# Start-up of the conditioned transformer block: per-quarter input loads and statistics, split weight and conditioning-row preparation, and filler rows of the score operands loaded from DRAM

A Trainium2 kernel in raw Bass, reviewed for correctness before it was run.

## The reference

~~~python
import numpy as np
import jax
import jax.numpy as jnp
def _softmax(x, axis=-1):
    return jax.nn.softmax(x, axis=axis)
def _gelu(x):
    return jax.nn.gelu(x, approximate=True)
def _silu(x):
    return jax.nn.silu(x)
def _sigmoid(x):
    return jax.nn.sigmoid(x)
def _layernorm(x, axis=-1, eps=1e-05):
    m = jnp.mean(x, axis=axis, keepdims=True)
    v = jnp.var(x, axis=axis, keepdims=True)
    return (x - m) / jnp.sqrt(v + eps)
def _scatter_add(tgt, idx, src, axis=0):
    return tgt.at[idx].add(src)
def _segment_sum(src, seg, n):
    return jax.ops.segment_sum(src, seg, n)
kernel_name = 'mk_cond_seq_d1_seqx_r8_bbfb42'
def setup_inputs(seed: int=0):
    np.random.seed(seed)
    _w = jnp.asarray
    def _rec_inputs():
        import jax
        import jax.numpy as jnp
        _rk = jax.random.key(seed)
        x = 1.648e-05 + 1 * jax.random.normal(jax.random.fold_in(_rk, 1), (16, 128, 144), jnp.float32)
        _lenS = 128 - jax.random.randint(jax.random.fold_in(_rk, 7), (16,), 0, max(1, 128 // 4) + 1, jnp.int32)
        _lenS2 = 128 - jax.random.randint(jax.random.fold_in(_rk, 8), (16,), 0, max(1, 128 // 4) + 1, jnp.int32)
        cond_1152 = 0.00914911 + 1.00357 * jax.random.normal(jax.random.fold_in(_rk, 11), (16, 144), jnp.float32)
        return (x, cond_1152)
    x, cond_1152 = _rec_inputs()
    def _L0_cond_setup():
        import jax, jax.numpy as jnp
        import numpy as np
        B, N, D = (8, 128, 144)
        H = 16
        HD = D // H
        HID = 4 * D
        EPS = 1e-06
        def _ln(x):
            mu = jnp.mean(x, axis=-1, keepdims=True)
            var = jnp.mean(jnp.square(x - mu), axis=-1, keepdims=True)
            return (x - mu) * jax.lax.rsqrt(var + EPS)
        def _modulate(x, shift, scale):
            return x * (1.0 + scale[:, None, :]) + shift[:, None, :]
        def _attn(x, w_qkv, b_qkv, w_proj, b_proj):
            b, n, d = x.shape
            qkv = (x @ w_qkv + b_qkv).reshape(b, n, 3, H, HD)
            q = qkv[:, :, 0].transpose(0, 2, 1, 3)
            k = qkv[:, :, 1].transpose(0, 2, 1, 3)
            v = qkv[:, :, 2].transpose(0, 2, 1, 3)
            scores = jnp.einsum('bhnd,bhmd->bhnm', q, k) * HD ** (-0.5)
            attn = jax.nn.softmax(scores, axis=-1)
            out = jnp.einsum('bhnm,bhmd->bhnd', attn, v)
            out = out.transpose(0, 2, 1, 3).reshape(b, n, d)
            return out @ w_proj + b_proj
        key = jax.random.key(seed)
        ks = jax.random.split(key, 12)
        s = 0.02
        return {'x': jax.random.normal(ks[0], (B, N, D), jnp.float32), 't_emb': jax.random.normal(ks[1], (B, D), jnp.float32), 'w_qkv': jax.random.normal(ks[2], (D, 3 * D), jnp.float32) * s, 'b_qkv': jax.random.normal(ks[3], (3 * D,), jnp.float32) * s, 'w_proj': jax.random.normal(ks[4], (D, D), jnp.float32) * s, 'b_proj': jax.random.normal(ks[5], (D,), jnp.float32) * s, 'w_fc1': jax.random.normal(ks[6], (D, HID), jnp.float32) * s, 'b_fc1': jax.random.normal(ks[7], (HID,), jnp.float32) * s, 'w_fc2': jax.random.normal(ks[8], (HID, D), jnp.float32) * s, 'b_fc2': jax.random.normal(ks[9], (D,), jnp.float32) * s, 'w_ada': jax.random.normal(ks[10], (D, 6 * D), jnp.float32) * s, 'b_ada': jax.random.normal(ks[11], (6 * D,), jnp.float32) * s}
    _L0_cond_all = _L0_cond_setup()
    _L0_cond_in = {k: v for k, v in _L0_cond_all.items() if k in ('w_qkv', 'b_qkv', 'w_proj', 'b_proj', 'w_fc1', 'b_fc1', 'w_fc2', 'b_fc2', 'w_ada', 'b_ada')}
    del _L0_cond_all
    return {'x': x, 'cond_1152': cond_1152, 'L0_cond_w_qkv': _L0_cond_in['w_qkv'], 'L0_cond_b_qkv': _L0_cond_in['b_qkv'], 'L0_cond_w_proj': _L0_cond_in['w_proj'], 'L0_cond_b_proj': _L0_cond_in['b_proj'], 'L0_cond_w_fc1': _L0_cond_in['w_fc1'], 'L0_cond_b_fc1': _L0_cond_in['b_fc1'], 'L0_cond_w_fc2': _L0_cond_in['w_fc2'], 'L0_cond_b_fc2': _L0_cond_in['b_fc2'], 'L0_cond_w_ada': _L0_cond_in['w_ada'], 'L0_cond_b_ada': _L0_cond_in['b_ada']}
def reference(x, cond_1152, L0_cond_w_qkv, L0_cond_b_qkv, L0_cond_w_proj, L0_cond_b_proj, L0_cond_w_fc1, L0_cond_b_fc1, L0_cond_w_fc2, L0_cond_b_fc2, L0_cond_w_ada, L0_cond_b_ada):
    import jax
    import jax.numpy as jnp
    def _L0_cond_ref(x, t_emb, w_qkv, b_qkv, w_proj, b_proj, w_fc1, b_fc1, w_fc2, b_fc2, w_ada, b_ada):
        import jax, jax.numpy as jnp
        import numpy as np
        B, N, D = (8, 128, 144)
        H = 16
        HD = D // H
        HID = 4 * D
        EPS = 1e-06
        def _ln(x):
            mu = jnp.mean(x, axis=-1, keepdims=True)
            var = jnp.mean(jnp.square(x - mu), axis=-1, keepdims=True)
            return (x - mu) * jax.lax.rsqrt(var + EPS)
        def _modulate(x, shift, scale):
            return x * (1.0 + scale[:, None, :]) + shift[:, None, :]
        def _attn(x, w_qkv, b_qkv, w_proj, b_proj):
            b, n, d = x.shape
            qkv = (x @ w_qkv + b_qkv).reshape(b, n, 3, H, HD)
            q = qkv[:, :, 0].transpose(0, 2, 1, 3)
            k = qkv[:, :, 1].transpose(0, 2, 1, 3)
            v = qkv[:, :, 2].transpose(0, 2, 1, 3)
            scores = jnp.einsum('bhnd,bhmd->bhnm', q, k) * HD ** (-0.5)
            attn = jax.nn.softmax(scores, axis=-1)
            out = jnp.einsum('bhnm,bhmd->bhnd', attn, v)
            out = out.transpose(0, 2, 1, 3).reshape(b, n, d)
            return out @ w_proj + b_proj
        ada = jax.nn.silu(t_emb) @ w_ada + b_ada
        shift_a, scale_a, gate_a, shift_f, scale_f, gate_f = jnp.split(ada, 6, axis=-1)
        x = x + gate_a[:, None, :] * _attn(_modulate(_ln(x), shift_a, scale_a), w_qkv, b_qkv, w_proj, b_proj)
        h = _modulate(_ln(x), shift_f, scale_f)
        h = jax.nn.gelu(h @ w_fc1 + b_fc1, approximate=True) @ w_fc2 + b_fc2
        return x + gate_f[:, None, :] * h
    x = _L0_cond_ref(x, cond_1152, L0_cond_w_qkv, L0_cond_b_qkv, L0_cond_w_proj, L0_cond_b_proj, L0_cond_w_fc1, L0_cond_b_fc1, L0_cond_w_fc2, L0_cond_b_fc2, L0_cond_w_ada, L0_cond_b_ada)
    return x
_drawn_inputs = setup_inputs
def setup_inputs(seed=0):
    import zlib
    import numpy as np
    out = dict(_drawn_inputs(seed))
    spreads = {}
    factors = {'cond_1152': 6.282,
     'L0_cond_w_qkv': 8.0,
     'L0_cond_b_qkv': 8.0,
     'L0_cond_w_proj': 8.0,
     'L0_cond_b_proj': 64.0,
     'L0_cond_w_fc1': 6.696,
     'L0_cond_b_fc1': 62.879,
     'L0_cond_w_fc2': 6.605,
     'L0_cond_b_fc2': 64.0,
     'L0_cond_w_ada': 5.884,
     'L0_cond_b_ada': 8.0}
    for name, (base, spread) in spreads.items():
        noise = np.random.default_rng([zlib.crc32(name.encode()), seed]).standard_normal(out[name].shape)
        drawn = base * np.exp(spread * noise) if base else spread * noise
        out[name] = jnp.asarray(drawn.astype(out[name].dtype))
    for name, factor in factors.items():
        out[name] = (out[name] * factor).astype(out[name].dtype)
    return out
~~~

## The kernel before

This version passed the check below.

Parts that the change does not touch are left out, as marked.

~~~python
from contextlib import ExitStack
import numpy as np
import concourse.bass as bass
from concourse import mybir
F32 = mybir.dt.float32
BF16 = mybir.dt.bfloat16
ACT = mybir.ActivationFunctionType
ALU = mybir.AluOpType
AX = mybir.AxisListType
B, N, D, H = 16, 128, 144, 16
HD = D // H
HID = 4 * D
P = 128
EPS = 1e-6
SCALE = float(HD) ** -0.5
LEFT = D - P
PARTS = 3
SPLIT_ROWS = 6 * LEFT
LROWS = SPLIT_ROWS + PARTS
GB = 2
GT = GB * N
GROUPS = B // GB
QKC = 3
QKR = 2 * D // QKC
PROD_ROWS = PARTS * PARTS * HD
MAX_ROW = 96
SROWS = MAX_ROW + PARTS
QUADS = H // 4
VW = HD + 1
SLOTS = 4
HCH = [(0, 128), (128, 128), (256, 128), (384, 96), (480, 96)]
NCH = len(HCH)
WCOLS = 3 * D + D + HID
C_V, C_P, C_F = 2 * D, 3 * D, 4 * D
BF16_ONES = float(np.array([0x3F803F80], np.uint32).view(np.float32)[0])
SPARE = 128
def build(nc, x, cond, w_all, w_fc2, w_ada, masks, out):
    ctx = ExitStack()
    with ctx:
        def sb(name, shape, dt=F32):
            return ctx.enter_context(nc.sbuf_tensor(name, shape, dt))
        def sem(name):
            return ctx.enter_context(nc.semaphore(name))
        bank = [ctx.enter_context(nc.psum_tensor(f"bank{i}", [P, 512], F32)) for i in range(8)]
        parts_d = nc.dram_tensor("parts_d", [B, PARTS + 2, HD, 2, H, N], BF16, kind="Internal").ap()
        left_d = nc.dram_tensor("left_d", [B, 4 * LEFT], F32, kind="Internal").ap()
        gate_d = nc.dram_tensor("gate_d", [B, 2 * D], F32, kind="Internal").ap()
# ... lines 48 to 105 left out
        atl = sb("atl", [LROWS, N], BF16)
        pr = sb("pr", [P, D])
        hg = sb("hg", [P, 2, NCH, GT])
        fr = sb("fr", [P, 2, GB, D])
        yo = sb("yo", [P, 2, GB, D])
        passed = sem("passed")
        cond_in, wa_in, wm_in, wrest_in, wl_in, w2_in, x_in = (sem(n) for n in (
            "cond_in", "wa_in", "wm_in", "wrest_in", "wl_in", "w2_in", "x_in"))
        consts, ident_zero, cleared, set_by_dve = sem("consts"), sem("ident_zero"), sem("cleared"), sem("set_by_dve")
        silu_exp, silu_step, silu_ready = sem("silu_exp"), sem("silu_step"), sem("silu_ready")
        ct_turned, ct_copied, ada_done, mod_ready = sem("ct_turned"), sem("ct_copied"), sem("ada_done"), sem("mod_ready")
        rows_ready, rows_out, bl_in, gates_in = sem("rows_ready"), sem("rows_out"), sem("bl_in"), sem("gates_in")
        wl_step, wl_ready = sem("wl_step"), sem("wl_ready")
        stat_step, mv_ready, ve_ready, rs_ready = sem("stat_step"), sem("mv_ready"), sem("ve_ready"), sem("rs_ready")
        xn_ready = [sem("xn_ready0"), sem("xn_ready2")]
        left_step = [sem("left_step0"), sem("left_step2")]
        left_ready = [sem("left_ready0"), sem("left_ready2")]
        xt_done = [sem("xt_done0"), sem("xt_done2")]
# ... lines 124 to 157 left out
        def _(sp):
            for s in (*parts_out, *y_out):
                sp.sem_inc(s, SPARE)
            sp.dma_start(cs[:, :], cond).then_inc(cond_in, 16)
            sp.dma_start(wa[:, :], w_ada[0:P, :]).then_inc(wa_in, 16)
            sp.dma_start(wal[:, :], w_ada[P:D + 1, :]).then_inc(wa_in, 16)
            for q in range(4):
                sp.dma_start(xs[:, 4 * q:4 * q + 4, :], x_tok[:, 4 * q:4 * q + 4, :]).then_inc(x_in, 16)
            sp.dma_start(msk[:, :], masks).then_inc(wl_in, 16)
            lrows, brow = w_all[P:D, :], w_all[D:D + 1, :]
            sp.dma_start(wlf[0:SPLIT_ROWS, :], bass.AP(tensor=lrows.tensor, offset=lrows.offset,
                         ap=[[0, 6], [WCOLS, LEFT], [1, WCOLS]])).then_inc(wl_in, 16)
            sp.dma_start(wlf[SPLIT_ROWS:LROWS, :], bass.AP(tensor=brow.tensor, offset=brow.offset,
                         ap=[[0, PARTS], [1, WCOLS]])).then_inc(wl_in, 16)
            sp.dma_start(wm[:, 0:C_P], w_all[0:P, 0:C_P]).then_inc(wm_in, 16)
            sp.wait_ge(rows_ready, 6)
            sp.dma_start(left_d, left_r[:, :]).then_inc(rows_out, 16)
            sp.dma_start(gate_d, gate_r[:, :]).then_inc(rows_out, 16)
            sp.wait_ge(rows_out, 32)
            sp.dma_start(bl[:, :, :], bass.AP(tensor=left_d.tensor, offset=left_d.offset,
                         ap=[[0, P], [1, B * 4 * LEFT]])).then_inc(bl_in, 16)
            sp.dma_start(wm[:, C_P:WCOLS], w_all[0:P, C_P:WCOLS]).then_inc(wrest_in, 16)
            sp.dma_start(gates[:, :, :], bass.AP(tensor=gate_d.tensor, offset=gate_d.offset,
                         ap=[[0, P], [1, B * 2 * D]])).then_inc(gates_in, 16)
            sp.dma_start(w2[:, 0:3, :], w_fc2[0:3 * P, :].rearrange("(c p) n -> p c n", p=P)).then_inc(w2_in, 16)
            sp.dma_start(w2[0:96, 3, :], w_fc2[HCH[3][0]:HCH[4][0], :]).then_inc(w2_in, 16)
            sp.dma_start(w2[0:97, 4, :], w_fc2[HCH[4][0]:HID + 1, :]).then_inc(w2_in, 16)
            def parts_store(g, p):
                sp.wait_ge(lo_ready, QKC * (g + 1) + SPARE)
                for b in range(GB):
                    dst = parts_d[bass.ds(g * GB + b, 1)].rearrange("o l (c e) a h t -> (e a h) (o l c) t", c=QKC)
                    src = qkp[:, p, :, :, b * N:(b + 1) * N].rearrange("p l c t -> p (l c) t")
                    sp.dma_start(dst[:, 0:PARTS * QKC], src).then_inc(parts_out[p], 16)
                    sp.dma_start(dst[:, PARTS * QKC:(PARTS + 2) * QKC], src[:, 0:2 * QKC]).then_inc(parts_out[p], 16)
            with sp.Fori(0, GROUPS // 2) as i:
                for p in range(2):
                    parts_store(2 * i + p, p)
            def qk_load(b, slot):
# ... lines 196 to 198 left out
                for tile, a, rot in ((kt, k, 0), (qt, q, block_of)):
                    src = bass.AP(tensor=a.tensor, offset=a.offset, ap=[[row, PARTS * HD], [rot, PARTS], [1, H * N]])
                    sp.dma_start(tile[0:PROD_ROWS, slot, :], src).then_inc(qk_in[slot], 16)
            def v_load(b, slot):
                sp.dma_start(vt[:, slot], v_all[:, bass.ds(b, 1)].rearrange("p o h w -> p (o h) w")).then_inc(v_in[slot], 16)
            def max_load(b, slot):
                sp.wait_ge(nmt_copied, b + 1)
                sp.dma_start(qt[MAX_ROW:SROWS, slot, :], nmt[:, :]).then_inc(max_in, 16)
            for p in range(2):
                sp.wait_ge(parts_out[p], SPARE + 64 * GROUPS // 2)
            sp.wait_ge(cleared, 2)
            for b in range(3):
                qk_load(b, b)
            sp.wait_ge(v_copied, SPARE + GROUPS)
            for b in range(2):
                v_load(b, b)
            max_load(0, 0)
# ... lines 216 to 227 left out
            with sp.Fori(0, GROUPS // 2) as i:
                for p in range(2):
                    g = 2 * i + p
                    sp.wait_ge(y_ready, GB * (g + 1) + SPARE)
                    sp.dma_start(out_tok[:, bass.ds(g * GB, GB), :], yo[:, p]).then_inc(y_out[p], 16)
            for p in range(2):
                sp.wait_ge(y_out[p], SPARE + 16 * GROUPS // 2)
        @block.gpsimd
        def _(pool):
            for s in (x1_ready, y_ready):
                pool.sem_inc(s, SPARE)
            nc.gpsimd.memset(ident[:, :], 0.0).then_inc(ident_zero, 1)
            nc.gpsimd.memset(ident_b[:, :], 0.0).then_inc(ident_zero, 1)
            pool.wait_ge(ident_zero, 2)
            for m in (ident, ident_b):
                nc.gpsimd.affine_select(out=m[:, :], in_=m[:, :], compare_op=ALU.not_equal, fill=1.0, base=0,
                                        pattern=[[-1, P]], channel_multiplier=1).then_inc(consts, 1)
            nc.gpsimd.memset(mhalf[:, :], -0.5).then_inc(ones_set, 1)
            nc.gpsimd.memset(zeros[:, :], 0.0).then_inc(ones_set, 1)
            nc.gpsimd.memset(epsilon[:, :], EPS).then_inc(ones_set, 1)
            nc.gpsimd.memset(lt[:, :, :, SPLIT_ROWS:LROWS], 1.0).then_inc(ones_set, 1)
            nc.gpsimd.memset(alt[:, SPLIT_ROWS:LROWS], 1.0).then_inc(ones_set, 1)
            nc.gpsimd.memset(v_all[:, :, :, HD:VW], 1.0).then_inc(ones_set, 1)
            pool.wait_ge(ones_set, 6)
            nc.gpsimd.memset(kt[64:MAX_ROW, :, :].bitcast(F32), 0.0).then_inc(cleared, 1)
            nc.gpsimd.memset(qt[64:MAX_ROW, :, :].bitcast(F32), 0.0).then_inc(cleared, 1)
            pool.wait_ge(cleared, 2)
            pool.wait_ge(mv_ready, B)
            nc.gpsimd.tensor_scalar(ve[:, :], mv[:, :, 1], EPS, None, ALU.add).then_inc(ve_ready, 1)
            pool.wait_ge(ve_ready, 1)
            pool.wait_ge(ones_set, 6)
            nc.gpsimd.tensor_tensor(rs[:, :], ve[:, :], mhalf[:, :], ALU.pow).then_inc(rs_ready, 1)
            def left_parts(ph, g, p):
                step = left_step[ph]
                shift, scale = 2 * ph * LEFT, (2 * ph + 1) * LEFT
                sh = bl[:, bass.ds(g * GB, GB), shift:shift + LEFT]
                L = lt[:, p, :, 0:SPLIT_ROWS].rearrange("p b (r w) -> p b r w", w=LEFT)
                a1 = L[:, :, 0]
                def times(v, r):
                    return v[:, :, None, :].to_broadcast([P, GB, r, LEFT])
                pool.wait_ge(xn_ready[ph], g + 1)
                nc.gpsimd.tensor_tensor(lm[:, :, :], xn[:, p, :, P:D], bl[:, bass.ds(g * GB, GB), scale:scale + LEFT],
                                        ALU.mult).then_inc(step, 1)
                pool.wait_ge(step, 4 * g + 1)
                nc.gpsimd.tensor_tensor(lv[:, :, :], lm[:, :, :], sh, ALU.add).then_inc(step, 1)
                nc.gpsimd.tensor_tensor(L[:, :, 0:3], times(lm, 3), times(sh, 3), ALU.add).then_inc(step, 1)
                pool.wait_ge(step, 4 * g + 3)
                nc.gpsimd.tensor_tensor(lr[:, :, :], lv[:, :, :], a1, ALU.subtract).then_inc(step, 1)
                nc.gpsimd.tensor_tensor(L[:, :, 3:5], times(lv, 2), times(a1, 2), ALU.subtract).then_inc(left_ready[ph], 1)
                pool.wait_ge(step, 4 * g + 4)
                pool.wait_ge(left_ready[ph], 2 * g + 1)
                nc.gpsimd.tensor_tensor(L[:, :, 5], lr[:, :, :], L[:, :, 3], ALU.subtract).then_inc(left_ready[ph], 1)
            pool.wait_ge(bl_in, 16)
            left_parts(0, 0, 0)
            left_parts(0, 1, 1)
            def pool_phase0(g, p):
                pool.wait_ge(xt_done[0], g + 1)
                left_parts(0, g + 2, p)
            with pool.Fori(0, GROUPS // 2 - 1) as i:
                for p in range(2):
                    pool_phase0(2 * i + p, p)
            def alt_parts(v, n):
                pool.wait_ge(at_ready, n + 1 + SPARE)
                pool.wait_ge(att_done, 2 * n + SPARE)
                la = alt[:, 0:SPLIT_ROWS].rearrange("p (r w) -> p r w", w=LEFT)
                nc.gpsimd.tensor_tensor(la[:, 0:3], v[:, None, :].to_broadcast([P, 3, LEFT]),
                                        zeros[:, None, :].to_broadcast([P, 3, LEFT]), ALU.add).then_inc(alt_step, 1)
                pool.wait_ge(alt_step, 2 * n + 1)
                nc.gpsimd.tensor_tensor(alr[:, :], v, la[:, 0], ALU.subtract).then_inc(alt_step, 1)
                nc.gpsimd.tensor_tensor(la[:, 3:5], v[:, None, :].to_broadcast([P, 2, LEFT]),
                                        la[:, 0:1].to_broadcast([P, 2, LEFT]), ALU.subtract).then_inc(alt_ready, 1)
                pool.wait_ge(alt_step, 2 * n + 2)
                pool.wait_ge(alt_ready, 2 * n + 1)
                nc.gpsimd.tensor_tensor(la[:, 5], alr[:, :], la[:, 3], ALU.subtract).then_inc(alt_ready, 1)
            def residual(n):
                pool.wait_ge(pr_ready, n + 1 + SPARE)
                nc.gpsimd.tensor_tensor(x1[:, bass.ds(n, 1)].rearrange("p o d -> p (o d)"), pr[:, :],
                                        xs[:, bass.ds(n, 1)].rearrange("p o d -> p (o d)"), ALU.add).then_inc(x1_ready, 1)
            def pool_attention(u, k, it):
                if isinstance(u, int) and u == 0:
# ... lines 308 to 313 left out
            def rstd2(g, p):
                pool.wait_ge(mv2_ready, GB * (g + 1))
                nc.gpsimd.tensor_tensor(ve2[:, p], mv2[:, p, :, 1], epsilon[:, :], ALU.add).then_inc(ve2_ready, 1)
                pool.wait_ge(ve2_ready, g + 1)
                nc.gpsimd.tensor_tensor(rs2[:, p], ve2[:, p], mhalf[:, 0:GB], ALU.pow).then_inc(rs2_ready, 1)
            def residual2(it, p):
                g = 2 * it + p
                for b in range(GB):
                    pool.wait_ge(fr_ready, GB * g + b + 1 + SPARE)
                    pool.wait_ge(y_out[p], 16 * it + SPARE)
                    nc.gpsimd.tensor_tensor(yo[:, p, b], fr[:, p, b],
                                            x1[:, bass.ds(g * GB + b, 1)].rearrange("p o d -> p (o d)"),
                                            ALU.add).then_inc(y_ready, 1)
            for g in range(2):
                rstd2(g, g)
                left_parts(1, g, g)
            with pool.Fori(0, GROUPS // 2 - 1) as i:
                for p in range(2):
                    g = 2 * i + p
                    rstd2(g + 2, p)
                    pool.wait_ge(xt_done[1], g + 1)
                    left_parts(1, g + 2, p)
                    residual2(i, p)
            for p in range(2):
                residual2(GROUPS // 2 - 1, p)
        @block.scalar
        def _(act):
            for s in (v_copied, ex_ready, ot_copied, att_copied, g_ready):
                act.sem_inc(s, SPARE)
            act.wait_ge(cond_in, 16)
            nc.scalar.activation(ce[:, :], cs[:, :], ACT.Exp, scale=-1.0).then_inc(silu_exp, 1)
            act.wait_ge(ada_done, 1)
            for q in range(4):
                nc.scalar.activation(mod[:, q, :], bank[2][:, q * B:(q + 1) * B], ACT.Copy, bias=float(q % 2))\
                    .then_inc(mod_ready, 1)
            def modulate(ph, g, p):
                act.wait_ge(xt_done[ph], g + 1)
                for b in range(GB):
                    s = bass.ds(g * GB + b, 1)
                    ins = nc.scalar.activation(ht[:, p, b * N:(b + 1) * N], bank[0][:, b * N:(b + 1) * N], ACT.Identity,
                                               bias=mod[:, 2 * ph, s], scale=mod[:, 2 * ph + 1, s])
                    ins.then_inc(ht_ready[ph], 1)
            act.wait_ge(mod_ready, 4)
            modulate(0, 0, 0)
            def act_phase0(it, p, last):
                g = 2 * it + p
                if not last:
                    modulate(0, g + 1, 1 - p)
                act.wait_ge(parts_out[p], 64 * it + SPARE)
                for c in range(QKC):
                    act.wait_ge(qk_done, QKC * g + c + 1)
                    nc.scalar.activation(qkp[:, p, 0, c, :], bank[2 + c][0:QKR, 0:GT], ACT.Copy).then_inc(hi_ready, 1)
                act.wait_ge(v_done, g + 1)
                nc.scalar.activation(v_all[:, bass.ds(g * GB, GB), :, 0:HD].rearrange("p b h d -> p (b h) d"),
                                     bank[5][:, 0:GB * D].rearrange("p (k d) -> p k d", d=HD),
                                     ACT.Copy).then_inc(v_copied, 1)
                for c in range(QKC):
                    act.wait_ge(rest_ready, QKC * g + c + 1 + SPARE)
                    nc.scalar.activation(qkp[:, p, 1, c, :], qkr[:, p, c, :], ACT.Copy).then_inc(mid_ready, 1)
            with act.Fori(0, GROUPS // 2 - 1) as i:
# ... lines 374 to 377 left out
            def nmt_copy(b):
                act.wait_ge(nmt_done, b + 1)
                nc.scalar.activation(nmt[:, :], bank[6][0:PARTS * H, 2 * N:2 * N + N // 2].bitcast(BF16), ACT.Copy)\
                    .then_inc(nmt_copied, 1)
            nmt_copy(0)
            def att_copy(n):
                act.wait_ge(att_done, 2 * n + 1 + SPARE)
                act.wait_ge(proj_done, n + SPARE)
                nc.scalar.activation(att[:, :], bank[6][:, 0:N], ACT.Copy).then_inc(att_copied, 1)
# ... lines 387 to 389 left out
            def act_attention(u, k, it):
                for i in range(QUADS):
                    act.wait_ge(st_done, QUADS * u + i + 1 + SPARE)
                    act.wait_ge(pv_done, QUADS * (u - 1) + i + 1 + SPARE)
                    nc.scalar.activation(ex[:, i, :], bank[2 + i % 2][:, :], ACT.Exp, scale=SCALE).then_inc(ex_ready, 1)
                    if i == 1 and ahead(u, 1):
                        act.wait_ge(max_in, 16 * (u + 1))
                        nmt_copy(u + 1)
                if not (isinstance(u, int) and u == 0):
                    att_copy(u - 1)
                act.wait_ge(pv_done, QUADS * (u + 1) + SPARE)
                act.wait_ge(on_done, u + SPARE)
                nc.scalar.activation(ot[:, :], bank[4][:, :], ACT.Copy).then_inc(ot_copied, 1)
            units(act, act_attention)
            att_copy(B - 1)
            modulate(1, 0, 0)
            def act_mlp(g, p, last):
                for c, (_, m) in enumerate(HCH):
                    act.wait_ge(f1_done, NCH * g + c + 1)
                    act.wait_ge(f2_done, GB * (g - 1) + SPARE)
                    nc.scalar.activation(hg[0:m, p, c, :], bank[2 + c % 4][0:m, 0:GT], ACT.Gelu_apprx_tanh)\
                        .then_inc(g_ready, 1)
# ... lines 412 to 419 left out
        def _(dve):
            for s in (lo_ready, rest_ready, pr_ready, at_ready, fr_ready):
                dve.sem_inc(s, SPARE)
            nc.vector.memset(bank[4][:, :], 0.0).then_inc(set_by_dve, 1)
            nc.vector.memset(ctl[:, :], 1.0).then_inc(silu_step, 1)
            nc.vector.memset(hg[96:97, :, NCH - 1, :], 1.0).then_inc(set_by_dve, 1)
            nc.vector.memset(kt[MAX_ROW:SROWS, :, :].bitcast(F32), BF16_ONES).then_inc(set_by_dve, 1)
            dve.wait_ge(silu_exp, 1)
            nc.vector.tensor_scalar(cr[:, :], ce[:, :], 1.0, None, ALU.add).then_inc(silu_step, 1)
            dve.wait_ge(silu_step, 2)
            nc.vector.reciprocal(ce[:, :], cr[:, :]).then_inc(silu_step, 1)
            dve.wait_ge(silu_step, 3)
            nc.vector.tensor_tensor(cr[:, :], cs[:, :], ce[:, :], ALU.mult).then_inc(silu_ready, 1)
            dve.wait_ge(ct_turned, 1)
            nc.vector.tensor_copy(ct[:, :], bank[0][:, 0:B]).then_inc(ct_copied, 1)
            nc.vector.tensor_copy(ctl[0:LEFT, :], bank[0][0:LEFT, B:2 * B]).then_inc(ct_copied, 1)
            dve.wait_ge(ada_done, 2)
            for f in range(2):
                src = bank[6 + f]
                left = 2 * f * LEFT
                nc.vector.tensor_copy(left_r[:, left:left + LEFT], src[0:B, P:D]).then_inc(rows_ready, 1)
                nc.vector.tensor_scalar(left_r[:, left + LEFT:left + 2 * LEFT], src[0:B, D + P:2 * D], 1.0, None,
                                        ALU.add).then_inc(rows_ready, 1)
                nc.vector.tensor_copy(gate_r[:, f * D:(f + 1) * D], src[0:B, 2 * D:3 * D]).then_inc(rows_ready, 1)
            for b in range(B):
                if b % 4 == 0:
                    dve.wait_ge(x_in, 64)
                nc.vector.bn_stats(st[:, b, :], xs[:, b, :]).then_inc(stat_step, 1)
            for b in range(B):
                dve.wait_ge(stat_step, b + 1)
                nc.vector.bn_aggr(mv[:, b, :], st[:, b, :]).then_inc(mv_ready, 1)
            def weight_parts(n, lo, hi):
                c = slice(lo, hi)
                nc.vector.tensor_copy(wlb[:, c], wlf[:, c]).then_inc(wl_step, 1)
                dve.wait_ge(wl_step, 3 * n + 1)
                nc.vector.scalar_tensor_tensor(out=wlr[:, c], in0=wlb[:, c], scalar=msk[:, 0:1], in1=wlf[:, c],
                                               op0=ALU.mult, op1=ALU.add).then_inc(wl_step, 1)
                dve.wait_ge(wl_step, 3 * n + 2)
                nc.vector.tensor_copy(wlb[:, c], wlr[:, c]).then_inc(wl_step, 1)
                dve.wait_ge(wl_step, 3 * n + 3)
                nc.vector.scalar_tensor_tensor(out=wl[:, c], in0=wlb[:, c], scalar=msk[:, 1:2], in1=wlr[:, c],
                                               op0=ALU.mult, op1=ALU.add).then_inc(wl_ready, 1)
            def normalise(ph, g, p):
                for b in range(GB):
# ... lines 464 to 469 left out
            def left_copy(ph, g, p):
                dve.wait_ge(xt_done[ph], g + 1)
                nc.vector.tensor_copy(hl[:, p, :], bank[1][0:LROWS, 0:GT // 2].bitcast(BF16)).then_inc(hl_ready[ph], 1)
            dve.wait_ge(rs_ready, 1)
            normalise(0, 0, 0)
            normalise(0, 1, 1)
            dve.wait_ge(wl_in, 48)
            weight_parts(0, 0, C_P)
            weight_parts(1, C_P, WCOLS)
            left_copy(0, 0, 0)
            def dve_phase0(g, p, more, last):
                if more:
                    dve.wait_ge(xt_done[0], g + 1)
                    normalise(0, g + 2, p)
                if not last:
                    left_copy(0, g + 1, 1 - p)
                dve.wait_ge(lo_ready, QKC * (g - 1) + SPARE)
# ... lines 487 to 493 left out
                                            ALU.subtract).then_inc(lo_ready, 1)
            with dve.Fori(0, GROUPS // 2 - 1) as i:
                for p in range(2):
                    dve_phase0(2 * i + p, p, True, False)
            dve_phase0(GROUPS - 2, 0, False, False)
            dve_phase0(GROUPS - 1, 1, False, True)
            def negated_max(b, q, i):
                dve.wait_ge(s_done, QUADS * b + i + 1)
                nc.vector.tensor_reduce(nm[:, q, 4 * i:4 * i + 4], bank[i % 2][:, :].rearrange("p (h m) -> p h m", h=4),
                                        AX.X, ALU.max, negate=True).then_inc(max_ready, 1)
            def max_parts(b, q):
                dve.wait_ge(max_ready, QUADS * (b + 1))
                dve.wait_ge(nmt_done, b)
# ... lines 507 to 522 left out
            def dve_divide(n):
                dve.wait_ge(rd_ready, n + 1)
                dve.wait_ge(att_done, 2 * n + SPARE)
                nc.vector.tensor_tensor(at[:, :].rearrange("p (h d) -> p h d", h=H), heads[:, :, 0:HD],
                                        rd[:, :, None].to_broadcast([P, H, HD]), ALU.mult).then_inc(at_ready, 1)
            def gate(n):
                dve.wait_ge(proj_done, n + 1 + SPARE)
                dve.wait_ge(x1_ready, n + SPARE)
                nc.vector.tensor_tensor(pr[:, :], bank[7][:, 0:D], gates[:, bass.ds(n, 1), 0:D].rearrange("p o d -> p (o d)"),
                                        ALU.mult).then_inc(pr_ready, 1)
            dve.wait_ge(gates_in, 16)
            def dve_attention(u, k, it):
                tail = not (isinstance(u, int) and u == 0)
# ... lines 536 to 548 left out
            def statistics2(g, p):
# ... lines 550 to 555 left out
                for b in range(GB):
                    nc.vector.bn_aggr(mv2[:, p, b, :], st2[:, p, b, :]).then_inc(mv2_ready, 1)
            def gate2(g, p):
                for b in range(GB):
# ... lines 560 to 585 left out
        def _(pe):
            for s in (pv_done, st_done, on_done, att_done, proj_done, f2_done):
                pe.sem_inc(s, SPARE)
            pe.wait_ge(consts, 2)
            pe.wait_ge(silu_ready, 1)
            nc.tensor.transpose(bank[0][:, 0:B], cr[:, 0:P], ident[0:B, 0:B])
            nc.tensor.transpose(bank[0][0:LEFT, B:2 * B], cr[:, P:D], ident[0:B, 0:B]).then_inc(ct_turned, 1)
            pe.wait_ge(ct_copied, 2)
            pe.wait_ge(wa_in, 32)
            for n, q in enumerate((0, 1, 3, 4)):
                dst = bank[2][:, n * B:(n + 1) * B]
                nc.tensor.matmul(dst, wa[:, q * D:q * D + P], ct[:, :], start=True, stop=False)
                mm = nc.tensor.matmul(dst, wal[:, q * D:q * D + P], ctl[:, :], start=False, stop=True)
            mm.then_inc(ada_done, 1)
            for f in range(2):
                dst, c = bank[6 + f][0:B, 0:3 * D], slice(f * 3 * D, (f + 1) * 3 * D)
                nc.tensor.matmul(dst, ct[:, :], wa[:, c], start=True, stop=False)
                mm = nc.tensor.matmul(dst, ctl[:, :], wal[:, c], start=False, stop=True)
            mm.then_inc(ada_done, 1)
            def turn(ph, g, p):
                pe.wait_ge(xn_ready[ph], g + 1)
                for b in range(GB):
                    nc.tensor.transpose(bank[0][:, b * N:(b + 1) * N], xn[:, p, b, 0:P], ident[:, :])
                pe.wait_ge(left_ready[ph], 2 * (g + 1))
                parts = bank[1][0:LROWS, 0:GT // 2].bitcast(BF16)
                for b in range(GB):
                    mm = nc.tensor.transpose(parts[:, b * N:(b + 1) * N], lt[:, p, b, :], ident_b[:, :])
                mm.then_inc(xt_done[ph], 1)
            pe.wait_ge(ones_set, 6)
            turn(0, 0, 0)
            pe.wait_ge(wm_in, 16)
            pe.wait_ge(wl_ready, 2)
            pe.wait_ge(mod_ready, 4)
            pe.wait_ge(cleared, 2)
            pe.wait_ge(set_by_dve, 3)
            def pe_phase0(g, p, last):
                if not last:
                    pe.wait_ge(ht_ready[0], GB * (g + 1))
                    pe.wait_ge(hl_ready[0], g + 1)
                    turn(0, g + 1, 1 - p)
                else:
                    pe.wait_ge(ht_ready[0], GB * (g + 1))
                    pe.wait_ge(hl_ready[0], g + 1)
                for c in range(QKC):
# ... lines 630 to 632 left out
                    nc.tensor.matmul(dst, wm[:, w], ht[:, p, :], start=True, stop=False)
                    nc.tensor.matmul(dst, wl[:, w], hl[:, p, :], start=False, stop=True).then_inc(qk_done, 1)
                pe.wait_ge(v_copied, g + SPARE)
                for b in range(GB):
                    dst, t = bank[5][:, b * D:(b + 1) * D], slice(b * N, (b + 1) * N)
                    nc.tensor.matmul(dst, ht[:, p, t], wm[:, C_V:C_P], start=True, stop=False)
                    mm = nc.tensor.matmul(dst, hl[:, p, t], wl[:, C_V:C_P], start=False, stop=True)
                mm.then_inc(v_done, 1)
            with pe.Fori(0, GROUPS // 2 - 1) as i:
                for p in range(2):
# ... lines 643 to 645 left out
            def scores_q(b, slot, i):
                for j in range(4):
                    mm = nc.tensor.matmul(bank[i % 2][:, j * N:(j + 1) * N], qt[0:MAX_ROW, slot, head(i, j)],
                                          kt[0:MAX_ROW, slot, head(i, j)], start=True, stop=True)
                mm.then_inc(s_done, 1)
            def scores_k(slot, i):
                for j in range(4):
                    mm = nc.tensor.matmul(bank[2 + i % 2][:, j * N:(j + 1) * N], kt[0:SROWS, slot, head(i, j)],
                                          qt[0:SROWS, slot, head(i, j)], start=True, stop=True)
                mm.then_inc(st_done, 1)
            def values(slot, i):
                for j in range(4):
                    mm = nc.tensor.matmul(bank[4][32 * j:32 * j + VW, i * N:(i + 1) * N], vt[:, slot, 4 * i + j, :],
                                          ex[:, i, j * N:(j + 1) * N], start=True, stop=True)
                mm.then_inc(pv_done, 1)
            def turn_max():
                pe.sem_inc(passed, 1)
                nc.tensor.transpose(bank[6][0:PARTS * H, 2 * N:2 * N + N // 2].bitcast(BF16),
                                    nmp[:, :, :].rearrange("p l h -> p (l h)"), ident_b[:, :]).then_inc(nmt_done, 1)
            pe.wait_ge(cleared, 2)
            pe.wait_ge(set_by_dve, 3)
            for b in range(2):
                pe.wait_ge(qk_in[b], 32)
                for i in range(QUADS):
                    if b + i // 2 > 0:
                        pe.wait_ge(max_ready, QUADS * b + i - 1)
                    scores_q(b, b, i)
# ... lines 673 to 677 left out
            def turn_result(n):
                pe.wait_ge(ot_copied, n + 1 + SPARE)
                pe.wait_ge(at_ready, n + SPARE)
                for i in range(QUADS):
                    mm = nc.tensor.transpose(bank[5][:, i * N:(i + 1) * N], ot[:, i * N:(i + 1) * N], ident[:, :])
                mm.then_inc(on_done, 1)
            def turn_back(n):
                pe.wait_ge(at_ready, n + 1 + SPARE)
                nc.tensor.transpose(bank[6][:, 0:N], at[:, 0:P], ident[:, :]).then_inc(att_done, 1)
            def turn_back_parts(n):
                pe.wait_ge(alt_ready, 2 * (n + 1))
# ... lines 689 to 691 left out
            def project(n):
                pe.wait_ge(att_copied, 2 * (n + 1) + SPARE)
                nc.tensor.matmul(bank[7][:, 0:D], att[:, :], wm[:, C_P:C_F], start=True, stop=False)
                nc.tensor.matmul(bank[7][:, 0:D], atl[:, :], wl[:, C_P:C_F], start=False, stop=True).then_inc(proj_done, 1)
            def pe_attention(u, k, it):
                tail = not (isinstance(u, int) and u == 0)
# ... lines 698 to 717 left out
                if ahead(u, 2):
                    pe.wait_ge(qk_in[k2], 32 * (it + 1 + (k + 2) // SLOTS))
                queries(0)
                pe.wait_ge(v_in[k % SLOTS], 16 * (it + 1 + k // SLOTS))
                pe.wait_ge(ot_copied, u + SPARE)
                pv(0)
# ... lines 724 to 734 left out
                if tail:
                    turn_back_parts(u - 1)
                pv(3)
                if tail:
                    project(u - 1)
            pe.wait_ge(wrest_in, 16)
            units(pe, pe_attention)
            turn_result(B - 1)
            turn_back(B - 1)
            turn_back_parts(B - 1)
            project(B - 1)
            turn(1, 0, 0)
            pe.wait_ge(w2_in, 48)
            pe.wait_ge(pr_ready, B + SPARE)
            def pe_mlp(g, p, last):
                def hidden(c):
# ... lines 751 to 755 left out
                    nc.tensor.matmul(dst, wm[:, w], ht[:, p, :], start=True, stop=False)
                    nc.tensor.matmul(dst, wl[:, w], hl[:, p, :], start=False, stop=True).then_inc(f1_done, 1)
                pe.wait_ge(ht_ready[1], GB * (g + 1))
                pe.wait_ge(hl_ready[1], g + 1)
# ... lines 760 to 765 left out
                for b in range(GB):
                    pe.wait_ge(fr_ready, GB * (g - 1) + b + 1 + SPARE)
                    for c, (_, m) in enumerate(HCH):
# ... lines 769 to 771 left out
                        mm = nc.tensor.matmul(bank[6 + b][:, 0:D], hg[0:rows, p, c, b * N:(b + 1) * N],
                                              w2[0:rows, c, :], start=(c == 0), stop=(c == NCH - 1))
                    mm.then_inc(f2_done, 1)
            with pe.Fori(0, GROUPS // 2 - 1) as i:
                for p in range(2):
                    pe_mlp(2 * i + p, p, False)
            pe_mlp(GROUPS - 2, 0, False)
            pe_mlp(GROUPS - 1, 1, True)
def part_masks():
    part = np.array([n for m in range(PARTS) for n in range(PARTS - m) for _ in range(LEFT)] + list(range(PARTS)))
    return np.stack([-(part > 0).astype(np.float32), -(part > 1).astype(np.float32)], axis=1)
def kernel(x, cond_1152, L0_cond_w_qkv, L0_cond_b_qkv, L0_cond_w_proj, L0_cond_b_proj, L0_cond_w_fc1,
           L0_cond_b_fc1, L0_cond_w_fc2, L0_cond_b_fc2, L0_cond_w_ada, L0_cond_b_ada):
    from concourse import bacc
    from concourse.bass_utils import run_bass_kernel_spmd
    def with_bias(w, b):
        return np.concatenate([np.asarray(w), np.asarray(b)[None]], axis=0)
    qkv = with_bias(L0_cond_w_qkv, L0_cond_b_qkv)
# ... lines 790 to 792 left out
        "cond": np.asarray(cond_1152),
        "w_all": np.concatenate([qk, qkv[:, 2 * D:], with_bias(L0_cond_w_proj, L0_cond_b_proj),
                                 with_bias(L0_cond_w_fc1, L0_cond_b_fc1)], axis=1),
        "w_fc2": with_bias(L0_cond_w_fc2, L0_cond_b_fc2),
        "w_ada": with_bias(L0_cond_w_ada, L0_cond_b_ada),
        "masks": part_masks(),
    }
    arrays = {f"in_{k}": np.ascontiguousarray(a) for k, a in arrays.items()}
    nc = bacc.Bacc("TRN2", target_bir_lowering=False, num_devices=1)
    args = [nc.dram_tensor(k, a.shape, mybir.dt.from_np(a.dtype), kind="ExternalInput").ap() for k, a in arrays.items()]
    args.append(nc.dram_tensor("out_x", (B, N, D), F32, kind="ExternalOutput").ap())
    build(nc, *args)
    result = run_bass_kernel_spmd(nc, [arrays], core_ids=[0])
    return result.results[0]["out_x"]
~~~

## The change

The change shortens the path to the first projection matmul. Input tokens arrive in four quarters with their own semaphores, and layernorm statistics and reciprocal deviations are computed per quarter. The conditioning rows needed first get a small matmul of their own, while gate rows and the weight rows for the output projection and MLP are prepared later. The zero and one rows below the products in `kt` and `qt` now come by DMA from a host array instead of engine memsets.

~~~diff
--- before.py
+++ after.py
@@ -33,9 +33,9 @@
 WCOLS = 3 * D + D + HID
 C_V, C_P, C_F = 2 * D, 3 * D, 4 * D
 BF16_ONES = float(np.array([0x3F803F80], np.uint32).view(np.float32)[0])
 SPARE = 128
-def build(nc, x, cond, w_all, w_fc2, w_ada, masks, out):
+def build(nc, x, cond, w_all, w_fc2, w_ada, masks, fill, out):
     ctx = ExitStack()
     with ctx:
         def sb(name, shape, dt=F32):
             return ctx.enter_context(nc.sbuf_tensor(name, shape, dt))
@@ -108,14 +108,16 @@
         hg = sb("hg", [P, 2, NCH, GT])
         fr = sb("fr", [P, 2, GB, D])
         yo = sb("yo", [P, 2, GB, D])
         passed = sem("passed")
-        cond_in, wa_in, wm_in, wrest_in, wl_in, w2_in, x_in = (sem(n) for n in (
-            "cond_in", "wa_in", "wm_in", "wrest_in", "wl_in", "w2_in", "x_in"))
-        consts, ident_zero, cleared, set_by_dve = sem("consts"), sem("ident_zero"), sem("cleared"), sem("set_by_dve")
+        cond_in, wa_in, wm_in, wrest_in, wl_in, wl2_in, w2_in = (sem(n) for n in (
+            "cond_in", "wa_in", "wm_in", "wrest_in", "wl_in", "wl2_in", "w2_in"))
+        x_in = [sem(f"x_in{q}") for q in range(4)]
+        consts, ident_zero, fill_in, set_by_dve = sem("consts"), sem("ident_zero"), sem("fill_in"), sem("set_by_dve")
         silu_exp, silu_step, silu_ready = sem("silu_exp"), sem("silu_step"), sem("silu_ready")
         ct_turned, ct_copied, ada_done, mod_ready = sem("ct_turned"), sem("ct_copied"), sem("ada_done"), sem("mod_ready")
-        rows_ready, rows_out, bl_in, gates_in = sem("rows_ready"), sem("rows_out"), sem("bl_in"), sem("gates_in")
+        rows_ready, bl_in, gates_in = sem("rows_ready"), sem("bl_in"), sem("gates_in")
+        left_out, gate_out = sem("left_out"), sem("gate_out")
         wl_step, wl_ready = sem("wl_step"), sem("wl_ready")
         stat_step, mv_ready, ve_ready, rs_ready = sem("stat_step"), sem("mv_ready"), sem("ve_ready"), sem("rs_ready")
         xn_ready = [sem("xn_ready0"), sem("xn_ready2")]
         left_step = [sem("left_step0"), sem("left_step2")]
@@ -160,24 +162,36 @@
                 sp.sem_inc(s, SPARE)
             sp.dma_start(cs[:, :], cond).then_inc(cond_in, 16)
             sp.dma_start(wa[:, :], w_ada[0:P, :]).then_inc(wa_in, 16)
             sp.dma_start(wal[:, :], w_ada[P:D + 1, :]).then_inc(wa_in, 16)
-            for q in range(4):
-                sp.dma_start(xs[:, 4 * q:4 * q + 4, :], x_tok[:, 4 * q:4 * q + 4, :]).then_inc(x_in, 16)
+            def x_load(q):
+                sp.dma_start(xs[:, 4 * q:4 * q + 4, :], x_tok[:, 4 * q:4 * q + 4, :]).then_inc(x_in[q], 16)
+            def left_rows_load(lo, hi, sem_in):
+                lrows, brow, n = w_all[P:D, lo:hi], w_all[D:D + 1, lo:hi], hi - lo
+                sp.dma_start(wlf[0:SPLIT_ROWS, lo:hi], bass.AP(tensor=lrows.tensor, offset=lrows.offset,
+                             ap=[[0, 6], [WCOLS, LEFT], [1, n]])).then_inc(sem_in, 16)
+                sp.dma_start(wlf[SPLIT_ROWS:LROWS, lo:hi], bass.AP(tensor=brow.tensor, offset=brow.offset,
+                             ap=[[0, PARTS], [1, n]])).then_inc(sem_in, 16)
+            x_load(0)
             sp.dma_start(msk[:, :], masks).then_inc(wl_in, 16)
-            lrows, brow = w_all[P:D, :], w_all[D:D + 1, :]
-            sp.dma_start(wlf[0:SPLIT_ROWS, :], bass.AP(tensor=lrows.tensor, offset=lrows.offset,
-                         ap=[[0, 6], [WCOLS, LEFT], [1, WCOLS]])).then_inc(wl_in, 16)
-            sp.dma_start(wlf[SPLIT_ROWS:LROWS, :], bass.AP(tensor=brow.tensor, offset=brow.offset,
-                         ap=[[0, PARTS], [1, WCOLS]])).then_inc(wl_in, 16)
+            left_rows_load(0, C_P, wl_in)
             sp.dma_start(wm[:, 0:C_P], w_all[0:P, 0:C_P]).then_inc(wm_in, 16)
-            sp.wait_ge(rows_ready, 6)
-            sp.dma_start(left_d, left_r[:, :]).then_inc(rows_out, 16)
-            sp.dma_start(gate_d, gate_r[:, :]).then_inc(rows_out, 16)
-            sp.wait_ge(rows_out, 32)
+            x_load(1)
+            sp.wait_ge(rows_ready, 2)
+            sp.dma_start(left_d, left_r[:, :]).then_inc(left_out, 16)
+            x_load(2)
+            x_load(3)
+            sp.wait_ge(left_out, 16)
             sp.dma_start(bl[:, :, :], bass.AP(tensor=left_d.tensor, offset=left_d.offset,
                          ap=[[0, P], [1, B * 4 * LEFT]])).then_inc(bl_in, 16)
+            for tile, rows in ((kt, SROWS - PROD_ROWS), (qt, MAX_ROW - PROD_ROWS)):
+                sp.dma_start(tile[PROD_ROWS:PROD_ROWS + rows, :, :].bitcast(F32), bass.AP(tensor=fill.tensor,
+                             offset=fill.offset, ap=[[H * N // 2, rows], [0, SLOTS], [1, H * N // 2]])).then_inc(fill_in, 16)
+            sp.wait_ge(rows_ready, 3)
+            sp.dma_start(gate_d, gate_r[:, :]).then_inc(gate_out, 16)
+            left_rows_load(C_P, WCOLS, wl2_in)
             sp.dma_start(wm[:, C_P:WCOLS], w_all[0:P, C_P:WCOLS]).then_inc(wrest_in, 16)
+            sp.wait_ge(gate_out, 16)
             sp.dma_start(gates[:, :, :], bass.AP(tensor=gate_d.tensor, offset=gate_d.offset,
                          ap=[[0, P], [1, B * 2 * D]])).then_inc(gates_in, 16)
             sp.dma_start(w2[:, 0:3, :], w_fc2[0:3 * P, :].rearrange("(c p) n -> p c n", p=P)).then_inc(w2_in, 16)
             sp.dma_start(w2[0:96, 3, :], w_fc2[HCH[3][0]:HCH[4][0], :]).then_inc(w2_in, 16)
@@ -205,9 +219,9 @@
                 sp.wait_ge(nmt_copied, b + 1)
                 sp.dma_start(qt[MAX_ROW:SROWS, slot, :], nmt[:, :]).then_inc(max_in, 16)
             for p in range(2):
                 sp.wait_ge(parts_out[p], SPARE + 64 * GROUPS // 2)
-            sp.wait_ge(cleared, 2)
+            sp.wait_ge(fill_in, 32)
             for b in range(3):
                 qk_load(b, b)
             sp.wait_ge(v_copied, SPARE + GROUPS)
             for b in range(2):
@@ -248,16 +262,16 @@
             nc.gpsimd.memset(lt[:, :, :, SPLIT_ROWS:LROWS], 1.0).then_inc(ones_set, 1)
             nc.gpsimd.memset(alt[:, SPLIT_ROWS:LROWS], 1.0).then_inc(ones_set, 1)
             nc.gpsimd.memset(v_all[:, :, :, HD:VW], 1.0).then_inc(ones_set, 1)
             pool.wait_ge(ones_set, 6)
-            nc.gpsimd.memset(kt[64:MAX_ROW, :, :].bitcast(F32), 0.0).then_inc(cleared, 1)
-            nc.gpsimd.memset(qt[64:MAX_ROW, :, :].bitcast(F32), 0.0).then_inc(cleared, 1)
-            pool.wait_ge(cleared, 2)
-            pool.wait_ge(mv_ready, B)
-            nc.gpsimd.tensor_scalar(ve[:, :], mv[:, :, 1], EPS, None, ALU.add).then_inc(ve_ready, 1)
-            pool.wait_ge(ve_ready, 1)
-            pool.wait_ge(ones_set, 6)
-            nc.gpsimd.tensor_tensor(rs[:, :], ve[:, :], mhalf[:, :], ALU.pow).then_inc(rs_ready, 1)
+            def rstd(q):
+                c = slice(4 * q, 4 * q + 4)
+                pool.wait_ge(mv_ready, 4 * q + 4)
+                nc.gpsimd.tensor_scalar(ve[:, c], mv[:, c, 1], EPS, None, ALU.add).then_inc(ve_ready, 1)
+                pool.wait_ge(ve_ready, q + 1)
+                nc.gpsimd.tensor_tensor(rs[:, c], ve[:, c], mhalf[:, c], ALU.pow).then_inc(rs_ready, 1)
+            rstd(0)
+            rstd(1)
             def left_parts(ph, g, p):
                 step = left_step[ph]
                 shift, scale = 2 * ph * LEFT, (2 * ph + 1) * LEFT
                 sh = bl[:, bass.ds(g * GB, GB), shift:shift + LEFT]
@@ -279,8 +293,10 @@
                 nc.gpsimd.tensor_tensor(L[:, :, 5], lr[:, :, :], L[:, :, 3], ALU.subtract).then_inc(left_ready[ph], 1)
             pool.wait_ge(bl_in, 16)
             left_parts(0, 0, 0)
             left_parts(0, 1, 1)
+            rstd(2)
+            rstd(3)
             def pool_phase0(g, p):
                 pool.wait_ge(xt_done[0], g + 1)
                 left_parts(0, g + 2, p)
             with pool.Fori(0, GROUPS // 2 - 1) as i:
@@ -341,9 +357,9 @@
             for s in (v_copied, ex_ready, ot_copied, att_copied, g_ready):
                 act.sem_inc(s, SPARE)
             act.wait_ge(cond_in, 16)
             nc.scalar.activation(ce[:, :], cs[:, :], ACT.Exp, scale=-1.0).then_inc(silu_exp, 1)
-            act.wait_ge(ada_done, 1)
+            act.wait_ge(ada_done, 2)
             for q in range(4):
                 nc.scalar.activation(mod[:, q, :], bank[2][:, q * B:(q + 1) * B], ACT.Copy, bias=float(q % 2))\
                     .then_inc(mod_ready, 1)
             def modulate(ph, g, p):
@@ -422,9 +438,8 @@
                 dve.sem_inc(s, SPARE)
             nc.vector.memset(bank[4][:, :], 0.0).then_inc(set_by_dve, 1)
             nc.vector.memset(ctl[:, :], 1.0).then_inc(silu_step, 1)
             nc.vector.memset(hg[96:97, :, NCH - 1, :], 1.0).then_inc(set_by_dve, 1)
-            nc.vector.memset(kt[MAX_ROW:SROWS, :, :].bitcast(F32), BF16_ONES).then_inc(set_by_dve, 1)
             dve.wait_ge(silu_exp, 1)
             nc.vector.tensor_scalar(cr[:, :], ce[:, :], 1.0, None, ALU.add).then_inc(silu_step, 1)
             dve.wait_ge(silu_step, 2)
             nc.vector.reciprocal(ce[:, :], cr[:, :]).then_inc(silu_step, 1)
@@ -432,23 +447,22 @@
             nc.vector.tensor_tensor(cr[:, :], cs[:, :], ce[:, :], ALU.mult).then_inc(silu_ready, 1)
             dve.wait_ge(ct_turned, 1)
             nc.vector.tensor_copy(ct[:, :], bank[0][:, 0:B]).then_inc(ct_copied, 1)
             nc.vector.tensor_copy(ctl[0:LEFT, :], bank[0][0:LEFT, B:2 * B]).then_inc(ct_copied, 1)
-            dve.wait_ge(ada_done, 2)
-            for f in range(2):
-                src = bank[6 + f]
-                left = 2 * f * LEFT
-                nc.vector.tensor_copy(left_r[:, left:left + LEFT], src[0:B, P:D]).then_inc(rows_ready, 1)
-                nc.vector.tensor_scalar(left_r[:, left + LEFT:left + 2 * LEFT], src[0:B, D + P:2 * D], 1.0, None,
-                                        ALU.add).then_inc(rows_ready, 1)
-                nc.vector.tensor_copy(gate_r[:, f * D:(f + 1) * D], src[0:B, 2 * D:3 * D]).then_inc(rows_ready, 1)
-            for b in range(B):
-                if b % 4 == 0:
-                    dve.wait_ge(x_in, 64)
-                nc.vector.bn_stats(st[:, b, :], xs[:, b, :]).then_inc(stat_step, 1)
-            for b in range(B):
-                dve.wait_ge(stat_step, b + 1)
-                nc.vector.bn_aggr(mv[:, b, :], st[:, b, :]).then_inc(mv_ready, 1)
+            def statistics(q):
+                dve.wait_ge(x_in[q], 16)
+                for b in range(4 * q, 4 * q + 4):
+                    nc.vector.bn_stats(st[:, b, :], xs[:, b, :]).then_inc(stat_step, 1)
+                for b in range(4 * q, 4 * q + 4):
+                    dve.wait_ge(stat_step, b + 1)
+                    nc.vector.bn_aggr(mv[:, b, :], st[:, b, :]).then_inc(mv_ready, 1)
+            statistics(0)
+            dve.wait_ge(ada_done, 1)
+            rows = bank[6][0:B, 0:6 * LEFT].rearrange("b (f q w) -> b f q w", f=2, w=LEFT)
+            left_rows = left_r[:, :].rearrange("b (f q w) -> b f q w", f=2, w=LEFT)
+            nc.vector.tensor_copy(left_rows[:, :, 0], rows[:, :, 0]).then_inc(rows_ready, 1)
+            nc.vector.tensor_scalar(left_rows[:, :, 1], rows[:, :, 1], 1.0, None, ALU.add).then_inc(rows_ready, 1)
+            statistics(1)
             def weight_parts(n, lo, hi):
                 c = slice(lo, hi)
                 nc.vector.tensor_copy(wlb[:, c], wlf[:, c]).then_inc(wl_step, 1)
                 dve.wait_ge(wl_step, 3 * n + 1)
@@ -474,10 +488,14 @@
             normalise(0, 0, 0)
             normalise(0, 1, 1)
             dve.wait_ge(wl_in, 48)
             weight_parts(0, 0, C_P)
-            weight_parts(1, C_P, WCOLS)
+            dve.wait_ge(ada_done, 3)
+            nc.vector.tensor_copy(gate_r[:, :], bank[7][0:B, 0:2 * D]).then_inc(rows_ready, 1)
+            statistics(2)
+            statistics(3)
             left_copy(0, 0, 0)
+            dve.wait_ge(rs_ready, 4)
             def dve_phase0(g, p, more, last):
                 if more:
                     dve.wait_ge(xt_done[0], g + 1)
                     normalise(0, g + 2, p)
@@ -496,8 +514,10 @@
                 for p in range(2):
                     dve_phase0(2 * i + p, p, True, False)
             dve_phase0(GROUPS - 2, 0, False, False)
             dve_phase0(GROUPS - 1, 1, False, True)
+            dve.wait_ge(wl2_in, 32)
+            weight_parts(1, C_P, WCOLS)
             def negated_max(b, q, i):
                 dve.wait_ge(s_done, QUADS * b + i + 1)
                 nc.vector.tensor_reduce(nm[:, q, 4 * i:4 * i + 4], bank[i % 2][:, :].rearrange("p (h m) -> p h m", h=4),
                                         AX.X, ALU.max, negate=True).then_inc(max_ready, 1)
@@ -591,18 +611,20 @@
             nc.tensor.transpose(bank[0][:, 0:B], cr[:, 0:P], ident[0:B, 0:B])
             nc.tensor.transpose(bank[0][0:LEFT, B:2 * B], cr[:, P:D], ident[0:B, 0:B]).then_inc(ct_turned, 1)
             pe.wait_ge(ct_copied, 2)
             pe.wait_ge(wa_in, 32)
+            last_dims = (wa[:, :].rearrange("p (q d) -> p q d", d=D), wal[:, :].rearrange("p (q d) -> p q d", d=D))
+            nc.tensor.matmul(bank[6][0:B, 0:6 * LEFT], ct[:, :], last_dims[0][:, :, P:D], start=True, stop=False)
+            nc.tensor.matmul(bank[6][0:B, 0:6 * LEFT], ctl[:, :], last_dims[1][:, :, P:D], start=False, stop=True)\
+                .then_inc(ada_done, 1)
             for n, q in enumerate((0, 1, 3, 4)):
                 dst = bank[2][:, n * B:(n + 1) * B]
                 nc.tensor.matmul(dst, wa[:, q * D:q * D + P], ct[:, :], start=True, stop=False)
                 mm = nc.tensor.matmul(dst, wal[:, q * D:q * D + P], ctl[:, :], start=False, stop=True)
             mm.then_inc(ada_done, 1)
-            for f in range(2):
-                dst, c = bank[6 + f][0:B, 0:3 * D], slice(f * 3 * D, (f + 1) * 3 * D)
-                nc.tensor.matmul(dst, ct[:, :], wa[:, c], start=True, stop=False)
-                mm = nc.tensor.matmul(dst, ctl[:, :], wal[:, c], start=False, stop=True)
-            mm.then_inc(ada_done, 1)
+            nc.tensor.matmul(bank[7][0:B, 0:2 * D], ct[:, :], last_dims[0][:, 2:6:3, :], start=True, stop=False)
+            nc.tensor.matmul(bank[7][0:B, 0:2 * D], ctl[:, :], last_dims[1][:, 2:6:3, :], start=False, stop=True)\
+                .then_inc(ada_done, 1)
             def turn(ph, g, p):
                 pe.wait_ge(xn_ready[ph], g + 1)
                 for b in range(GB):
                     nc.tensor.transpose(bank[0][:, b * N:(b + 1) * N], xn[:, p, b, 0:P], ident[:, :])
@@ -613,12 +635,10 @@
                 mm.then_inc(xt_done[ph], 1)
             pe.wait_ge(ones_set, 6)
             turn(0, 0, 0)
             pe.wait_ge(wm_in, 16)
-            pe.wait_ge(wl_ready, 2)
+            pe.wait_ge(wl_ready, 1)
             pe.wait_ge(mod_ready, 4)
-            pe.wait_ge(cleared, 2)
-            pe.wait_ge(set_by_dve, 3)
             def pe_phase0(g, p, last):
                 if not last:
                     pe.wait_ge(ht_ready[0], GB * (g + 1))
                     pe.wait_ge(hl_ready[0], g + 1)
@@ -661,10 +681,11 @@
             def turn_max():
                 pe.sem_inc(passed, 1)
                 nc.tensor.transpose(bank[6][0:PARTS * H, 2 * N:2 * N + N // 2].bitcast(BF16),
                                     nmp[:, :, :].rearrange("p l h -> p (l h)"), ident_b[:, :]).then_inc(nmt_done, 1)
-            pe.wait_ge(cleared, 2)
-            pe.wait_ge(set_by_dve, 3)
+            pe.wait_ge(fill_in, 32)
+            pe.wait_ge(set_by_dve, 2)
+            pe.wait_ge(rows_ready, 3)
             for b in range(2):
                 pe.wait_ge(qk_in[b], 32)
                 for i in range(QUADS):
                     if b + i // 2 > 0:
@@ -737,8 +758,9 @@
                 pv(3)
                 if tail:
                     project(u - 1)
             pe.wait_ge(wrest_in, 16)
+            pe.wait_ge(wl_ready, 2)
             units(pe, pe_attention)
             turn_result(B - 1)
             turn_back(B - 1)
             turn_back_parts(B - 1)
@@ -779,8 +801,12 @@
             pe_mlp(GROUPS - 1, 1, True)
 def part_masks():
     part = np.array([n for m in range(PARTS) for n in range(PARTS - m) for _ in range(LEFT)] + list(range(PARTS)))
     return np.stack([-(part > 0).astype(np.float32), -(part > 1).astype(np.float32)], axis=1)
+def below_products():
+    rows = np.zeros((SROWS - PROD_ROWS, H * N // 2), np.float32)
+    rows[MAX_ROW - PROD_ROWS:] = BF16_ONES
+    return rows
 def kernel(x, cond_1152, L0_cond_w_qkv, L0_cond_b_qkv, L0_cond_w_proj, L0_cond_b_proj, L0_cond_w_fc1,
            L0_cond_b_fc1, L0_cond_w_fc2, L0_cond_b_fc2, L0_cond_w_ada, L0_cond_b_ada):
     from concourse import bacc
     from concourse.bass_utils import run_bass_kernel_spmd
@@ -795,8 +821,9 @@
                                  with_bias(L0_cond_w_fc1, L0_cond_b_fc1)], axis=1),
         "w_fc2": with_bias(L0_cond_w_fc2, L0_cond_b_fc2),
         "w_ada": with_bias(L0_cond_w_ada, L0_cond_b_ada),
         "masks": part_masks(),
+        "fill": below_products(),
     }
     arrays = {f"in_{k}": np.ascontiguousarray(a) for k, a in arrays.items()}
     nc = bacc.Bacc("TRN2", target_bir_lowering=False, num_devices=1)
     args = [nc.dram_tensor(k, a.shape, mybir.dt.from_np(a.dtype), kind="ExternalInput").ap() for k, a in arrays.items()]
~~~

## The check

The check is the build for the chip, then a run in the instruction-level simulator with its race detector on. The run must end, and the outputs must be finite and agree with the reference within bounds. The ways it can end:

A. it passes
B. a data race: two accesses to the same memory (SBUF, PSUM or DRAM) that nothing orders, a PSUM bank conflict among them
C. a semaphore race: a wait that different increments can meet, or an increment or clear that is not ordered with a wait and can change what the wait sees
D. deadlock or hang: instructions wait on each other for ever, whether the build finds the cycle, the simulator stops, or the run times out
E. NaN or inf turns up in an output or on the way
F. wrong values: finite, but they differ from the reference by more than the check allows
G. a read of memory that was never written or still holds another tile's data, or an access out of bounds
H. the build refuses the kernel: no space, an operand or instruction that the hardware rules do not allow, or a check of the builder such as low-precision accumulation
I. the chip stops the program with an error

## The review, before the run

**PSUM bank 4, the place that deserves the least trust.** DVE's first instruction is `memset(bank[4][:, :], 0.0).then_inc(set_by_dve, 1)`. Phase 0 writes bank 4 (`bank[2 + c]`, c = 2). The old `pe.wait_ge(set_by_dve, 3)` ahead of phase 0 is gone, and `pe.wait_ge(set_by_dve, 2)` comes only before attention.
- What remains is PE's waits on later DVE increments, among them `ct_copied` 2, `xn_ready` and `wl_ready` 1.
- The Trainium skill's PSUM page calls the VectorE queue strict FIFO.
- The version that passed issued sixteen `bn_stats` and then waited `stat_step >= b + 1`. That only makes sense if one engine's increments are taken in order.
- A later DVE increment therefore implies the memset is done. Some risk of B stays.

**PSUM banks 2, 6 and 7.**
- PE now fills bank 6 (`ada_done` 1), bank 2 (2) and bank 7 (3). DVE waits 1 for bank 6 and 3 for bank 7; ACT waits 2 for bank 2. All match.
- Phase 0 uses banks 0 to 5, with `mod_ready` 4 guarding bank 2.
- Banks 6 and 7 are rewritten only in attention and the MLP, after `pe.wait_ge(rows_ready, 3)`. The three increments are two left-row copies and one gate copy.

**Row layout.**
- Bank 6 column q·16+w holds chunk q, dims 128 to 143. The view `(f q w)` with f=2 has three q per f, so q 0 and 1 are shift and scale for each half.
- `left_r` has 64 columns, giving two q per f: offsets 32f and 32f+16, the same as before.
- `2:6:3` picks chunks 2 and 5, the two gates, as 288 columns. This fits one bank.
- The moving operands are three-dimensional against a flat output of equal size, 96 and 288 elements. A builder shape check is the only doubt.

**Statistics.**
- Each `x_in[q]` has one DMA and a wait of 16.
- `rstd(q)` waits `mv_ready` 4q+4 and `ve_ready` q+1.
- DVE's `rs_ready` 1 covers batches 0 to 3, exactly groups 0 and 1. `rs_ready` 4 precedes the remaining groups.
- Pool sees `mv_ready` 16 before `residual` reads `xs`, so all four loads are ordered with that read.

**Deadlock.**
- SP waits `rows_ready` 2 after issuing x quarters 0 and 1. DVE needs only quarter 0 and `ada_done` 1 to reach it.
- `rows_ready` 3 needs `rs_ready` 1, `x_in[1]`, `wl_in` 48 and `ada_done` 3, all independent of later SP work.
- Pool's `rstd(2)` follows two `left_parts` calls, which need `bl_in` and `xn_ready` 2. DVE supplies the latter before its wait on `rs_ready` 4.
- `left_copy(0, 0, 0)` needs the first `turn`, which needs only group 0. No cycle.

**Weights.**
- `wl_in` totals 16 + 32 = 48 and `wl2_in` totals 32.
- Phase 0 reads `wl` below `C_P`, covered by `wl_ready` 1. Projection and MLP follow `wl_ready` 2.
- `weight_parts(1)` writes disjoint columns, and its `wl_step` thresholds start at 4, correct after three increments.
- The new column slice keeps row pitch `WCOLS` in the source pattern.

**Filler rows.**
- `kt` rows 81 to 98 get 18 host rows and `qt` rows 81 to 95 get 15, in all four slots.
- Host rows 15 to 17 hold the bf16 ones pattern and land on `kt` rows 96 to 98.
- `qk_load` writes rows 0 to 80 and `max_load` writes `qt` rows 96 to 98. Nothing overlaps and nothing read is left unwritten.
- The two DMAs sum to 32; PE and SP both wait 32. A start at partition 81 is a DMA, not an engine operand.
- The zero step in the middle of the source has a precedent in the `kt` load, where `rot` is 0.

**Dropped `cleared`.** SP used it to know that the ones column of `v_all` was set. That order now runs from `ones_set` 6 on Pool through `rs_ready`, DVE and `lo_ready` to SP.

**DRAM round trips.** `left_d` and `gate_d` each have their own semaphore and a wait of 16 before the read-back.

**Arguments.** `fill` is last in `arrays`, just before `out`, matching the signature.

A 83%, B 6%, C 1%, D 2%, E 1%, F 2%, G 1%, H 4%, I 0%.

Forecast: A

## The result

The version passed the check.

## Why

The check passed, so what needs explaining is why each moved or removed wait was still covered.

**Bank 4.** DVE's `nc.vector.memset(bank[4][:, :], 0.0)` is the first engine instruction in DVE code, after sequencer `sem_inc`s. Phase 0 on PE writes bank 4 as `bank[2 + c]` with c = 2, and its own `set_by_dve` wait is gone. PE still waits for later DVE increments, among them `ct_copied` 2, `xn_ready[0]` 1, `wl_ready` 1 and `hl_ready[0]` 1. If DVE completes in order, any of these implies the memset is done. The race detector was on and raised nothing, so this order was enough for it.

**Banks 6, 2 and 7.** PE raises `ada_done` in that order. DVE reads bank 6 after 1, ACT reads bank 2 after 2, and DVE reads bank 7 after 3. Leaving ACT at `ada_done` 1 would have let it read bank 2 before or during PE's writes. Later writers of banks 6 and 7 follow `pe.wait_ge(rows_ready, 3)`: two left-row instructions (a copy and an add of 1.0) plus one gate copy make 3.

**Quarter loads.** `x_load(0)` and `x_load(1)` can be in flight together. Each has its own `x_in[q]` and a wait of 16. One shared semaphore with waits of 16, 32 and so on could have been met by a mix of both loads' partial increments.

**Statistics.** `rstd(q)` waits for `mv_ready` 4q+4, which is 4, 8, 12 and 16. DVE normalises groups 0 and 1, which are batches 0 to 3, after `rs_ready` 1. Groups 2 and up follow `dve.wait_ge(rs_ready, 4)`. Without that second wait, the order of the later groups' `rs` columns would have rested on Pool completing in order, through `left_ready[0]` and `xt_done[0]`.

**No cycle.** In Pool code, `left_parts(0, 1, 1)` stands before `rstd(2)`. In DVE code, `normalise(0, 1, 1)` stands before the wait for `rs_ready` 4. Pool therefore gets its `xn_ready[0]` of 2 before DVE waits for `rs_ready` 4. Had DVE waited for `rs_ready` 4 before normalising group 1, each would have waited for the other.

**Weights.** Phase 0 needs columns below `C_P`, hence `wl_ready` 1. `project` reads `wl[:, C_P:C_F]` after `pe.wait_ge(wl_ready, 2)`. The new loads slice only columns, so the row step stays `WCOLS`. A step of `n` would have read the wrong elements for every row after the first.

**Filler rows.** `PROD_ROWS` is 81, `MAX_ROW` 96 and `SROWS` 99. `kt` takes 18 host rows at 81 to 98, with the ones pattern from host row 15, which is `kt` row 96. `qt` takes 15 zero rows at 81 to 95. `qk_load` fills 0 to 80, so the two writes no longer overlap. The two DMAs give 32, which both waiters require.

**Layout.** Bank 6 holds six chunks of 16. The view with f = 2 has three chunks per half, and chunks 0 and 1 are shift and scale. `2:6:3` selects chunks 2 and 5, the gates. The pass shows the builder accepts these strided moving operands.

**Not settled.** The pass does not say which of PE's several later waits on DVE the detector used for bank 4. It shows no time, so the intended shorter start is not confirmed. None of the slips above was run.

## On a chip

No chip run is shown. The bank 4 order rests on DVE completing in order, which the Trainium skill's PSUM page supports with strict FIFO queues for VectorE; that page also says overlapping access by two engines to one bank and quadrant ends with status 1004 and can corrupt data. Whether the start is faster on a chip is open.

## The review in hindsight

The forecast of A was right. The deciding step was to take each deleted wait and look for what still orders the same pair: bank 4 through later DVE increments, banks 6 and 7 through `rows_ready` 3, and the ones column of `v_all` through `ones_set`. The counts were worked out with real values, and the deadlock trace compared the code order on Pool and DVE.

One step was thinner than it reads. The review argued from `stat_step` that one engine's increments are taken in order: "That only makes sense if one engine's increments are taken in order." That line shows order within a single semaphore, awaited by DVE itself. Bank 4 needs order between a memset that raises `set_by_dve` and later increments of other semaphores seen by PE. The strict FIFO statement, which speaks of queue order, is the review's support for that, and the review kept 6% on B.

## What to carry to other kernels

When a wait is deleted, list every pair of accesses it ordered and find a remaining wait for each, such as one on an increment attached to a later engine instruction of the same in-order engine; an increment made by the sequencer alone, or by a later DMA that the engine issues, does not show that the engine's earlier compute has finished unless the engine had waited for it or drained before. When one load is split so that consumers start on the first piece, give each piece in flight its own semaphore; the Trainium skill's DMA page says partial increments of two DMAs can otherwise meet one wait. When work is reordered across engines, redo the thresholds for each consumer and compare code order on both sides of every mutual wait.
